# A change to a kernel

A Trainium2 kernel in raw Bass. Each change is traced through the code before it is run; then its result is given, and at the end why.

## The inputs

The reference program's inputs, by name, type and shape:

~~~text
L0_attn_x: float32 [4, 1024, 512]
L0_attn_qkv_w: float32 [1536, 512]
L0_attn_qkv_norm_w: float32 [512]
L0_attn_proj_w: float32 [512, 512]
L0_attn_proj_norm_w: float32 [512]
L0_attn_norm_w: float32 [512]
L0_attn_s: float32 [16]
L0_ffn_w_gate: float32 [2048, 512]
L0_ffn_w_up: float32 [2048, 512]
L0_ffn_w_down: float32 [512, 2048]
~~~

## The kernel

This version passes the check below. Parts that the changes do not touch are left out, as marked.

~~~python
import numpy as np
import concourse.bass as bass
from concourse import mybir
F32, F16, U32, I32 = mybir.dt.float32, mybir.dt.float16, mybir.dt.uint32, mybir.dt.int32
ALU = mybir.AluOpType
ACT = mybir.ActivationFunctionType
AX = mybir.AxisListType
P = 128
D = 512
KT = D // P
HEADS, HD = 16, 32
HPG = P // HD
GROUPS = HEADS // HPG
BATCH, SEQ = 4, 1024
TOK = BATCH * SEQ
BLK = 512
TPB = BLK // P
BPB = SEQ // BLK
NBLK = TOK // BLK
HALF = 2 * P
HID = 2048
HT = HID // P
NQ = 4
HPQ = HT // NQ
STEPS = 2 * GROUPS
LN_EPS, RMS_EPS, OUT_EPS = 1e-5, float(np.finfo(np.float32).eps), 1e-6
MAGIC = 1.5 * 2.0 ** 23
LEAST = 1e-12
X_SCALE = 2.0 ** 10
H_SCALE = 2.0 ** 9
QKV_SCALE = 2.0 ** -4
SCORE_SCALE = 2.0 ** -20
QL_SCALE = 2.0 ** -24
OUT_UNIT = 2.0 ** 32
class Count:
    def __init__(self, nc, name, per, before=0):
        self.sem, self.per, self.before = nc.alloc_semaphore(name), per, before
    def at(self, blk, k):
        if isinstance(blk, int):
            return self.before + self.per * blk + k
        return blk * self.per + (self.before + k)
def schedule():
    tiles = [[(kind, h) for h in range(HPQ * q, HPQ * (q + 1)) for kind in ("G", "U")] for q in range(NQ)]
    down = [[("D", q, c) for c in range(TPB)] for q in range(NQ)]
    def mix(q):
        return [x for n in range(TPB) for x in (*tiles[q][2 * n:2 * n + 2], down[q - 1][n])]
    fill = iter(tiles[0] + mix(1) + mix(2) + tiles[3] + down[2] + down[3])
    def f(n=1):
        return [next(fill) for _ in range(n)]
    seq = [("V", 0), ("V", 1), ("Q", 0), ("K", 0)]
    for s in range(STEPS):
        after = s == GROUPS
# ... lines 53 to 64 left out
    seq += f() + [("PJ", 3)] + f() + [("TH", 2), ("TH", 3)] + f()
    assert not list(fill)
    return seq
SEQUENCE = schedule()
FIRST_TILES = [("ST", 0), ("TX", 0), ("TX", 1), ("TH", 0), ("TH", 1),
               ("ST", 1), ("TX", 2), ("TX", 3), ("TH", 2), ("TH", 3)]
Y_ADDS = [it for it in SEQUENCE if it[0] in ("D", "PJ")]
POOLED = [it for it in SEQUENCE if it[0] in ("V", "Q", "K", "KT", "KV", "ZT", "PJ", "TX", "TH", "D")]
N_SHARED = 4
assert len(POOLED) % N_SHARED == 0
def build(nc, x, qkv_t, proj_t, gate_t, up_t, down_t, qn_w, on_w, pn_w, s_row, s_part, out):
    def sb(name, shape, dt):
        return nc.alloc_sbuf_tensor(name, shape, dt)
    wg = [sb(f"wg_{n}", [P, KT, HID], F16) for n in ("hi", "lo")]
    wu = [sb(f"wu_{n}", [P, KT, HID], F16) for n in ("hi", "lo")]
    wd = [sb(f"wd_{n}", [P, HT, D], F16) for n in ("hi", "lo")]
    wq = sb("wq", [P, KT, 3 * D], F16)
    wp = sb("wp", [P, KT, D], F16)
    arena = sb("arena", [P, 8192], F32)
    gated = [[arena[:, 2048 * b + 1024 * n:2048 * b + 1024 * (n + 1)].bitcast(F16)
              .rearrange("p (t n) -> p t n", t=HPQ) for n in range(2)] for b in range(2)]
    y = arena[:, 4096:6144].rearrange("p (c n) -> p c n", c=TPB)
# ... lines 87 to 92 left out
    xin = sb("xin", [P, 2, D], F32)
# ... lines 94 to 100 left out
    state = sb("state", [P, 2, GROUPS, P], F32)
# ... lines 102 to 106 left out
    mask = sb("mask", [P, HEADS, P], F32)
    lam_q = sb("lam_q", [P, GROUPS, P], F32)
    lam_k = sb("lam_k", [P, GROUPS, P], F32)
    diag = sb("diag", [P, P], F32)
    qn_b = sb("qn_b", [P, D], F32)
    on2_b = sb("on2_b", [P, D], F32)
    op_b = sb("op_b", [P, D], F32)
    ident = sb("ident", [P, P], F32)
    sr = sb("sr", [P, HEADS], F32)
    sp = sb("sp", [P, GROUPS], F32)
    head = sb("head", [P, 5, HEADS], F32)
    part = sb("part", [P, 6, GROUPS], F32)
    pm = sb("pm", [P, 16], F32)
    am = sb("am", [P, 16], F32)
    p2 = sb("p2", [P, 16], F32)
    ip = sb("ip", [P, 16], F32)
    ws = sb("ws", [P, 16], F32)
    sgate = sb("sgate", [P, NQ], F32)
    cu = sb("cu", [P, NQ], F32)
    cd = sb("cd", [P, NQ], F32)
    beta = sb("beta", [P, 16], F32)
    st6 = sb("st6", [P, 2, 6], F32)
    idle = sb("idle", [P, 1], F32)
    mv = sb("mv", [P, 2, 2], F32)
    var_ab = sb("var_ab", [P, 3, 2], F32)
    rs = sb("rs", [P, 2, 2], F32)
    mhalf = sb("mhalf", [P, 4], F32)
    nrm = sb("nrm", [P, 5, 2], F32)
    banks = [nc.alloc_psum_tensor(f"bank{n}", [P, 512], F32) for n in range(8)]
    b_gate, b_up, b_sc, b_o = banks[0], banks[1], banks[2], banks[3]
    shared = banks[4:8]
    def bank_of(it):
        return shared[POOLED.index(it) % N_SHARED]
    C = lambda name, per, before=0: Count(nc, name, per, before)
# ... lines 141 to 146 left out
    ve = {k: C("dve_" + k, n, b) for k, n, b in (
        ("V", 4, 0), ("Q", 8, 1), ("K", 8, 1), ("KT", 8, 1), ("KVM", 8, 1), ("S1", 8, 0), ("S2", 8, 0),
        ("SM", 16, 1), ("SL", 16, 0), ("OUT", 8, 1), ("SUM", 4, 1), ("U", 2, 0), ("ZN", 4, 0), ("Z", 4, 1),
        ("Y", 20, 21), ("XN", 4, 4), ("H", 4, 4), ("TX", 4, 4), ("TH", 4, 4), ("VAR", 2, 2),
        ("GT", 16, 1), ("GL", 16, 1), ("CHAIN", 12, 12))}
    po = {k: C("pool_" + k, n, b) for k, n, b in (("RS", 2, 2), ("R", 2, 0))}
    ld_x = [C(f"ld_x{n}", 32, 32) for n in range(2)]
    ld_y, st_y = C("ld_y", 16), C("st_y", 64, 16)
    def sem(name):
        return nc.alloc_semaphore(name)
    ld_tab, ld_proj, ld_rows = sem("ld_tab"), sem("ld_proj"), sem("ld_rows")
    ld_qkv = [sem(f"ld_qkv{n}") for n in range(KT)]
    ld_piece = [sem(f"ld_piece{n}") for n in range(3)]
    s_ident, s_iota, s_set, s_exp, s_mask, s_tab = (sem(n) for n in (
        "ident", "iota", "set", "exp", "masked", "tables"))
    s_pro, s_sum, s_tern, s_red, s_all, s_scale, s_whi, s_wlo, s_ones, s_ffn = (sem(n) for n in (
        "pro_chain", "beta_sum", "ternary", "piece_max", "piece_allmax", "piece_scale", "piece_hi",
        "piece_lo", "beta_total", "ffn_ready"))
    pieces = [(kind, q) for q in range(NQ) for kind in ("gate", "up", "down")]
    dram = {"gate": gate_t, "up": up_t, "down": down_t}
    def slot(n):
        return arena[:, 2048 * (n % 3):2048 * (n % 3 + 1)].rearrange("p (k n) -> p k n", k=4)
    def piece_parts(n):
        kind, q = pieces[n]
        if kind == "down":
            return [w[:, HPQ * q:HPQ * (q + 1), :] for w in wd]
        return [w[:, :, 512 * q:512 * (q + 1)] for w in (wg if kind == "gate" else wu)]
    def shared_free(it, blk, executed):
        order = [i for i in POOLED if i in executed]
        n, at = order.index(it), bank_of(it)
        for back in range(1, len(order) + 1):
            other = order[n - back]
            if bank_of(other) is at:
                wrapped = n - back < 0
                break
        if wrapped and isinstance(blk, int):
            return None
        cnt, k = {"D": lambda: (ve["Y"], Y_ADDS.index(other) + 1), "PJ": lambda: (ve["Y"], Y_ADDS.index(other) + 1),
                  "ZT": lambda: (ve["Z"], other[1] + 1), "KV": lambda: (ve["KVM"], other[1] + 1),
                  }.get(other[0], lambda: (ve[other[0]], other[1] + 1))()
        return cnt.sem, cnt.at(blk, k - (cnt.per if wrapped else 0))
    def tensor_item(e, it, blk, executed):
        kind = it[0]
        if kind in ("NA", "NR", "ST"):
            return
        if kind in ("V", "Q", "K", "KT", "KV", "ZT", "PJ", "TX", "TH", "D"):
            free = shared_free(it, blk, executed)
            if free:
                e.wait_ge(*free)
            bank = bank_of(it)
        def products(dst, lhs, rhs, start=True, stop=True):
            for n, (a, b) in enumerate(zip(lhs, rhs)):
                last = e.matmul(dst, a, b, start=start and n == 0, stop=stop and n == len(lhs) - 1)
            return last
# ... lines 201 to 206 left out
        elif kind in ("Q", "K"):
# ... lines 208 to 219 left out
            last.then_inc(pe["KT"].sem, 1)
# ... lines 221 to 230 left out
            e.wait_ge(ve["KT"].sem, ve["KT"].at(blk, s + 1))
# ... lines 232 to 265 left out
        elif kind in ("TX", "TH"):
# ... lines 267 to 272 left out
        elif kind in ("G", "U"):
            h = it[1]
            if (kind, h) == ("G", 0):
                e.wait_ge(ve["TX"].sem, ve["TX"].at(blk, 0))
                e.wait_ge(s_ffn, NQ)
            t = slice(P * h, P * (h + 1))
            w, bank, free = (wg, b_gate, ac["SILU"]) if kind == "G" else (wu, b_up, ve["GT"])
            e.wait_ge(free.sem, free.at(blk, h))
            products(bank[:, :], [w[n][:, k, t] for k in range(KT) for n in (0, 0, 1)],
                     [xt[n][:, k, :] for k in range(KT) for n in (0, 1, 0)]).then_inc(pe[kind].sem, 1)
        elif kind == "D":
            _, q, c = it
            e.wait_ge(ve["GL"].sem, ve["GL"].at(blk, HPQ * (q + 1)))
            g, t = gated[q % 2], slice(P * c, P * (c + 1))
            products(bank[:, :], [g[n][:, i, t] for i in range(HPQ) for n in (0, 0, 1)],
                     [wd[n][:, HPQ * q + i, :] for i in range(HPQ) for n in (0, 1, 0)]).then_inc(pe["D"].sem, 1)
    def scalar_item(e, it, blk):
        kind = it[0]
# ... lines 291 to 304 left out
            e.wait_ge(pe["KT"].sem, pe["KT"].at(blk, it[1] + 1))
            e.activation(kt[0][:, :], bank_of(it)[:, 0:HALF], ACT.Copy).then_inc(ac["KT"].sem, 1)
# ... lines 307 to 321 left out
        elif kind in ("TX", "TH"):
# ... lines 323 to 330 left out
            e.wait_ge(pe["G"].sem, pe["G"].at(blk, h + 1))
            e.wait_ge(ve["GL"].sem, ve["GL"].at(blk, h))
# ... lines 333 to 336 left out
            e.wait_ge(ve["GT"].sem, ve["GT"].at(blk, h + 1))
            e.activation(gated[q % 2][0][:, h % HPQ, :], sg[:, :], ACT.Copy).then_inc(ac["GH"].sem, 1)
    chain = [0]
    def vector_item(e, it, blk):
        kind = it[0]
        def lo(dst, src, scale, hi, ready, k):
            e.wait_ge(ready.sem, ready.at(blk, k))
            if scale == 1.0:
                return e.tensor_tensor(dst, src, hi, ALU.subtract)
            return e.scalar_tensor_tensor(out=dst, in0=src, scalar=scale, in1=hi, op0=ALU.mult, op1=ALU.subtract)
        def link(ins):
            chain[0] += 1
            ins.then_inc(ve["CHAIN"].sem, 1)
            e.wait_ge(ve["CHAIN"].sem, ve["CHAIN"].at(blk, chain[0]))
# ... lines 351 to 374 left out
            lo(kt[1][:, :], bank_of(it)[:, 0:HALF], 1.0, kt[0][:, :], ac["KT"], s + 1).then_inc(ve["KT"].sem, 1)
# ... lines 376 to 394 left out
                                   in1=kvm[:, 1, :], op0=ALU.mult, op1=ALU.add).then_inc(ve["S2"].sem, 1)
# ... lines 396 to 417 left out
                                   op0=ALU.mult, op1=ALU.add).then_inc(ve["U"].sem, 1)
# ... lines 419 to 426 left out
        elif kind in ("PJ", "D"):
# ... lines 428 to 467 left out
            e.wait_ge(pe["U"].sem, pe["U"].at(blk, h + 1))
            e.wait_ge(ac["SILU"].sem, ac["SILU"].at(blk, h + 1))
            e.scalar_tensor_tensor(out=sg[:, :], in0=b_up[:, :], scalar=cu[:, q:q + 1], in1=sg[:, :],
                                   op0=ALU.mult, op1=ALU.mult).then_inc(ve["GT"].sem, 1)
            lo(gated[q % 2][1][:, h % HPQ, :], sg[:, :], 1.0, gated[q % 2][0][:, h % HPQ, :], ac["GH"], h + 1)\
                .then_inc(ve["GL"].sem, 1)
    def pool_item(e, it, blk):
        if it[0] == "ST":
            e.wait_ge(ve["VAR"].sem, ve["VAR"].at(blk, it[1] + 1))
            e.tensor_tensor(rs[:, :, :], var_ab[:, 0:2, :], mhalf[:, :].rearrange("p (a b) -> p a b", a=2), ALU.pow)\
                .then_inc(po["RS"].sem, 1)
        elif it[0] == "NR":
            e.wait_ge(ve["U"].sem, ve["U"].at(blk, it[1] + 1))
            e.tensor_tensor(nrm[:, 4, :], nrm[:, 3, :], mhalf[:, 0:2], ALU.pow).then_inc(po["R"].sem, 1)
    def load_x(e, blk, row, c):
        if not (isinstance(blk, int) and c < 2):
            e.wait_ge(pe["TH"].sem, pe["TH"].at(blk, c - 1))
        src = x[bass.ds(row + P * c, P), :] if not isinstance(row, int) else x[row + P * c:row + P * (c + 1), :]
        e.dma_start(xin[:, c % 2, :], src).then_inc(ld_x[c % 2].sem, 16)
    def blocks(e, body, batch=None):
        with e.Fori(0, BATCH) as b:
            if batch:
                batch()
            with e.Fori(0, BPB) as hb:
                body(b * BPB + hb)
    with nc.Block() as block:
        @block.sync
        def _(e):
            e.sem_inc(st_y.sem, st_y.before)
            for c in range(2):
                load_x(e, -1, 0, c)
            for c in range(KT):
                e.dma_start(arena[:, 1536 * c:1536 * (c + 1)], qkv_t[:, 1536 * c:1536 * (c + 1)]).then_inc(ld_qkv[c], 16)
            e.dma_start(arena[:, 6144:8192], proj_t).then_inc(ld_proj, 16)
            for c in range(2, TPB):
                load_x(e, -1, 0, c)
            for n, (kind, q) in enumerate(pieces):
                if n < 3:
                    e.wait_ge(s_tern, KT)
                else:
                    e.wait_ge(s_wlo, n - 2)
                e.dma_start(slot(n), dram[kind][q, :, :, :]).then_inc(ld_piece[n % 3], 16)
            e.wait_ge(s_wlo, len(pieces))
            def body(blk):
                e.wait_ge(st_y.sem, st_y.at(blk, 0))
                e.dma_start(y[:, :, :], x[bass.ds(blk * BLK, BLK), :].rearrange("(c p) n -> p c n", p=P))\
                    .then_inc(ld_y.sem, 16)
                ahead = (blk + 1) % NBLK * BLK
                for c in range(TPB):
                    load_x(e, blk, ahead, c)
                for c in range(TPB):
                    k = max(n for n, it in enumerate(Y_ADDS) if it[-1] == c) + 1
                    e.wait_ge(ve["Y"].sem, ve["Y"].at(blk, k))
                    e.dma_start(out[bass.ds(blk * BLK + P * c, P), :], y[:, c, :]).then_inc(st_y.sem, 16)
            blocks(e, body)
            e.wait_ge(st_y.sem, st_y.at(NBLK, 0))
        @block.gpsimd
        def _(e):
            e.memset(ident[:, :], 0.0).then_inc(s_ident, 1)
            e.wait_ge(s_ident, 1)
            e.affine_select(out=ident[:, :], in_=ident[:, :], compare_op=ALU.not_equal, fill=1.0, base=0,
                            pattern=[[-1, P]], channel_multiplier=1).then_inc(s_ident, 1)
            e.memset(mhalf[:, :], -0.5).then_inc(s_ident, 1)
            e.iota(sm[:, 0, :].bitcast(I32), [[1, P]], base=0, channel_multiplier=-1).then_inc(s_iota, 1)
            e.iota(sm[:, 1, :].bitcast(I32), [[1, P]], base=0, channel_multiplier=0).then_inc(s_iota, 1)
            e.wait_ge(s_ident, 3)
            for it in FIRST_TILES[:5]:
                pool_item(e, it, -1)
            e.wait_ge(s_exp, 1)
            e.affine_select(out=mask[:, :, :], in_=mask[:, :, :], compare_op=ALU.is_ge, fill=0.0, base=0,
                            pattern=[[0, HEADS], [1, P]], channel_multiplier=-1).then_inc(s_mask, 1)
            for it in FIRST_TILES[5:]:
                pool_item(e, it, -1)
            for n in range(len(pieces)):
                e.wait_ge(s_red, n + 1)
                e.partition_all_reduce(am[:, n:n + 1], pm[:, n:n + 1], P, bass.bass_isa.ReduceOp.max).then_inc(s_all, 1)
            def body(blk):
                for it in SEQUENCE:
                    pool_item(e, it, blk)
            blocks(e, body)
        @block.scalar
        def _(e):
            e.sem_inc(ac["SILU"].sem, ac["SILU"].before)
            for dst, src in ((sr[:, :], s_row.partition_broadcast(P)), (sp[:, :], s_part)):
                e.dma_start(dst, src).then_inc(ld_tab, 16)
            for dst, src in ((qn_b[:, :], qn_w), (on2_b[:, :], on_w), (op_b[:, :], pn_w)):
                e.dma_start(dst, src.partition_broadcast(P)).then_inc(ld_rows, 16)
            e.wait_ge(s_set, 2)
            for h in range(HEADS):
                last = e.activation(mask[:, h, :], ramp_diff, ACT.Exp, scale=head[:, 0, h:h + 1],
                                    bias=head[:, 1, h:h + 1])
            last.then_inc(s_exp, 1)
            for j in range(GROUPS):
                e.activation(lam_q[:, j, :], ramp, ACT.Exp, scale=part[:, 0, j:j + 1], bias=part[:, 1, j:j + 1])
                e.activation(lam_k[:, j, :], ramp_back, ACT.Exp, scale=part[:, 0, j:j + 1], bias=part[:, 2, j:j + 1])
            e.activation(head[:, 2, :], head[:, 1, :], ACT.Exp, scale=-1.0)
            e.activation(part[:, 4, :], part[:, 0, :], ACT.Exp, scale=float(P))
            e.activation(part[:, 5, :], part[:, 2, :], ACT.Exp, scale=-1.0).then_inc(s_exp, 1)
            for it in FIRST_TILES:
                scalar_item(e, it, -1)
            for n in range(len(pieces)):
                e.wait_ge(s_scale, n + 1)
                e.activation(piece_parts(n)[0], slot(n), ACT.Copy, scale=ws[:, n:n + 1]).then_inc(s_whi, 1)
            def body(blk):
                for it in SEQUENCE:
                    scalar_item(e, it, blk)
            blocks(e, body)
        @block.tensor
        def _(e):
            e.sem_inc(pe["ZT"].sem, pe["ZT"].before)
            e.wait_ge(s_ident, 2)
            for it in FIRST_TILES[:5]:
                tensor_item(e, it, -1, FIRST_TILES)
            for n in range(2):
                e.wait_ge(s_sum, n + 1)
                e.matmul(b_gate[:, n:n + 1] if n == 0 else b_up[:, 0:1], state[:, 0, 0, :], beta[:, n:n + 1],
                         start=True, stop=True).then_inc(s_ones, 1)
            for it in FIRST_TILES[5:]:
                tensor_item(e, it, -1, FIRST_TILES)
            e.wait_ge(s_tab, 1)
            def body(blk):
                for it in SEQUENCE:
                    tensor_item(e, it, blk, SEQUENCE)
            blocks(e, body)
        @block.vector
        def _(e):
            done = [0]
            def link(ins):
                done[0] += 1
                ins.then_inc(s_pro, 1)
                e.wait_ge(s_pro, done[0])
# ... lines 599 to 604 left out
                e.memset(diag[r, r], 1.0)
            for name in ("Q", "K", "KT", "KVM", "SM", "OUT", "SUM", "Z", "Y", "GT", "GL"):
                e.sem_inc(ve[name].sem, ve[name].before)
            e.wait_ge(ld_tab, 32)
            e.tensor_scalar(head[:, 0, :], sr[:, :], -1.0, None, ALU.mult)
            e.tensor_scalar(part[:, 0, :], sp[:, :], -1.0, None, ALU.mult)
            e.tensor_scalar(head[:, 1, :], sr[:, :], 0.0, float(P - 1), ALU.min, ALU.mult)
# ... lines 612 to 614 left out
            e.tensor_scalar(ramp_diff, sm[:, 0, :].bitcast(I32), 0.0, None, ALU.max)
            e.tensor_scalar(ramp_back, sm[:, 1, :].bitcast(I32), -1.0, float(P), ALU.mult, ALU.add)
            e.tensor_copy(ramp, sm[:, 1, :].bitcast(I32)).then_inc(s_set, 1)
            e.wait_ge(ld_rows, 48)
            e.tensor_reduce(am[:, 12:13], qn_b[:, :], axis=AX.X, op=ALU.max, apply_absolute_value=True)
            link(e.tensor_reduce(am[:, 13:14], op_b[:, :], axis=AX.X, op=ALU.max, apply_absolute_value=True))
            def power(a, b):
                link(e.tensor_scalar(am[:, a:b], am[:, a:b], LEAST, None, ALU.max))
                link(e.tensor_scalar(p2[:, a:b].bitcast(U32), am[:, a:b].bitcast(U32), 0x7F800000, None, ALU.bitwise_and))
                link(e.reciprocal(ip[:, a:b], p2[:, a:b]))
            power(12, 14)
            link(e.tensor_scalar(qn_b[:, :], qn_b[:, :], ip[:, 12:13], H_SCALE, ALU.mult, ALU.mult))
            for it in FIRST_TILES[:5]:
                vector_item(e, it, -1)
            link(e.tensor_tensor(op_b[:, :], op_b[:, :], on2_b[:, :], ALU.mult))
            e.tensor_scalar(op_b[:, :], op_b[:, :], ip[:, 13:14], H_SCALE, ALU.mult, ALU.mult)
            e.tensor_tensor(on2_b[:, :], on2_b[:, :], on2_b[:, :], ALU.mult)
            for c in range(KT):
                e.wait_ge(ld_qkv[c], 16)
                last = e.tensor_reduce(beta[:, 12 + c:13 + c], arena[:, 1536 * c:1536 * (c + 1)], axis=AX.X,
                                       op=ALU.add, apply_absolute_value=True)
            link(last)
            e.tensor_reduce(beta[:, 0:1], beta[:, 12:16], axis=AX.X, op=ALU.add).then_inc(s_sum, 1)
            e.wait_ge(ld_proj, 16)
            e.tensor_reduce(beta[:, 1:2], arena[:, 6144:8192], axis=AX.X, op=ALU.add,
                            apply_absolute_value=True).then_inc(s_sum, 1)
            e.wait_ge(s_ones, 2)
            link(e.tensor_scalar(beta[:, 2:3], b_gate[:, 0:1], 1.0 / (3 * D * D), 1e-5, ALU.mult, ALU.max))
            link(e.tensor_scalar(beta[:, 3:4], b_up[:, 0:1], 1.0 / (D * D), 1e-5, ALU.mult, ALU.max))
            link(e.reciprocal(beta[:, 4:6], beta[:, 2:4]))
            for a in range(KT + 1):
                lo_, hi_ = (1536 * a, 1536 * (a + 1)) if a < KT else (6144, 8192)
                w, sc = arena[:, lo_:hi_], beta[:, 4:5] if a < KT else beta[:, 5:6]
                dst = wq[:, a, :] if a < KT else wp[:, :, :].rearrange("p k n -> p (k n)")
                link(e.tensor_scalar(w, w, sc, MAGIC, ALU.mult, ALU.add))
                link(e.tensor_scalar(w, w, -MAGIC, 1.0, ALU.add, ALU.min))
                e.tensor_scalar(dst, w, -1.0, None, ALU.max).then_inc(s_tern, 1)
            link(e.tensor_scalar(beta[:, 6:7], beta[:, 2:3], p2[:, 12:13], 1.0 / H_SCALE, ALU.mult, ALU.mult))
            e.tensor_scalar(beta[:, 8:9], beta[:, 3:4], p2[:, 13:14], 1.0 / H_SCALE, ALU.mult, ALU.mult)
            link(e.tensor_scalar(beta[:, 7:8], beta[:, 6:7], beta[:, 6:7], OUT_UNIT * HD ** -0.5, ALU.mult, ALU.mult))
            e.wait_ge(s_exp, 2)
            link(e.tensor_scalar(head[:, 3, :], head[:, 2, :], beta[:, 6:7], beta[:, 7:8], ALU.mult, ALU.mult))
            e.tensor_scalar(lam_q[:, :, :], lam_q[:, :, :], QL_SCALE, None, ALU.mult)
            e.tensor_scalar(lam_k[:, :, :], lam_k[:, :, :], QKV_SCALE, None, ALU.mult)
            e.wait_ge(s_mask, 1)
            e.tensor_scalar(mask[:, :, :], mask[:, :, :], SCORE_SCALE, None, ALU.mult).then_inc(s_tab, 1)
            for it in FIRST_TILES[5:]:
                vector_item(e, it, -1)
            for n in range(len(pieces) + 1):
                if n < len(pieces):
                    e.wait_ge(ld_piece[n % 3], 16 * (n // 3 + 1))
                    e.tensor_reduce(pm[:, n:n + 1], slot(n), axis=AX.XY, op=ALU.max,
                                    apply_absolute_value=True).then_inc(s_red, 1)
                if n:
                    m = n - 1
                    e.wait_ge(s_all, m + 1)
                    power(m, m + 1)
                    e.tensor_scalar(ws[:, m:m + 1], ip[:, m:m + 1], 2.0 ** 14, None, ALU.mult).then_inc(s_scale, 1)
                    e.wait_ge(s_scale, m + 1)
                    hi_part, lo_part = piece_parts(m)
                    e.wait_ge(s_whi, m + 1)
                    e.scalar_tensor_tensor(out=lo_part, in0=slot(m), scalar=ws[:, m:m + 1], in1=hi_part,
                                           op0=ALU.mult, op1=ALU.subtract).then_inc(s_wlo, 1)
            for q in range(NQ):
                g, u, d = 3 * q, 3 * q + 1, 3 * q + 2
                last = e.tensor_scalar(sgate[:, q:q + 1], p2[:, g:g + 1], 2.0 ** -24, None, ALU.mult)
                if q == 0:
                    last.then_inc(ve["CHAIN"].sem, 2)
                e.tensor_scalar(cu[:, q:q + 1], ip[:, g:g + 1], 2.0 ** -29, None, ALU.mult)
                link(e.tensor_scalar(cd[:, q:q + 1], p2[:, g:g + 1], p2[:, u:u + 1], 2.0 ** -9, ALU.mult, ALU.mult))
                e.tensor_scalar(cd[:, q:q + 1], cd[:, q:q + 1], p2[:, d:d + 1], None, ALU.mult).then_inc(s_ffn, 1)
            e.wait_ge(s_ffn, NQ)
            def body(blk):
                chain[0] = 0
                for it in SEQUENCE:
                    vector_item(e, it, blk)
                assert chain[0] == ve["CHAIN"].per
            blocks(e, body, lambda: e.memset(state[:, 0, :, :], 0.0))
def kernel(L0_attn_x, L0_attn_qkv_w, L0_attn_qkv_norm_w, L0_attn_proj_w, L0_attn_proj_norm_w,
           L0_attn_norm_w, L0_attn_s, L0_ffn_w_gate, L0_ffn_w_up, L0_ffn_w_down):
    import concourse.bacc as bacc
    from concourse.bass_utils import run_bass_kernel_spmd
    def a(t):
        return np.asarray(t)
    hidden = lambda w: a(w).T.reshape(KT, P, NQ, HID // NQ).transpose(2, 1, 0, 3)
    arrays = {
        "x": a(L0_attn_x).reshape(TOK, D),
        "qkv_t": a(L0_attn_qkv_w).T.reshape(KT, P, 3 * D).transpose(1, 0, 2).reshape(P, KT * 3 * D),
        "proj_t": a(L0_attn_proj_w).T.reshape(KT, P, D).transpose(1, 0, 2).reshape(P, KT * D),
        "gate_t": hidden(L0_ffn_w_gate),
        "up_t": hidden(L0_ffn_w_up),
        "down_t": a(L0_ffn_w_down).T.reshape(NQ, HPQ, P, D).transpose(0, 2, 1, 3),
        "qn_w": a(L0_attn_qkv_norm_w), "on_w": a(L0_attn_norm_w), "pn_w": a(L0_attn_proj_norm_w),
        "s_row": a(L0_attn_s),
        "s_part": np.repeat(a(L0_attn_s).reshape(GROUPS, HPG).T, HD, axis=0),
    }
    arrays = {n: np.ascontiguousarray(t) for n, t in arrays.items()}
    nc = bacc.Bacc("TRN2", target_bir_lowering=False, num_devices=1)
    aps = [nc.dram_tensor(n, t.shape, mybir.dt.from_np(t.dtype), kind="ExternalInput").ap() for n, t in arrays.items()]
    out = nc.dram_tensor("out", (TOK, D), F32, kind="ExternalOutput").ap()
    build(nc, *aps, out)
    r = run_bass_kernel_spmd(nc, [arrays], core_ids=[0])
    return r.results[0]["out"].reshape(BATCH, SEQ, D)
~~~

## The check

Each version is built for the chip and then run in the instruction-level simulator with its race detector on. The run must end, and the outputs must be finite and agree with the reference within bounds. A version can fail by a data race, a semaphore race, a deadlock, NaN or inf, wrong values, a read of memory that it has not written, or a refusal by the build. The simulator fills memory that was never written with NaN and refuses most reads of bytes that still belong to an earlier tile.

## Change 1, to the kernel above

~~~diff
--- before.py
+++ after.py
@@ -23,6 +23,7 @@
 NQ = 4
 HPQ = HT // NQ
 STEPS = 2 * GROUPS
+SMALL = 276
 LN_EPS, RMS_EPS, OUT_EPS = 1e-5, float(np.finfo(np.float32).eps), 1e-6
 MAGIC = 1.5 * 2.0 ** 23
 LEAST = 1e-12
@@ -65,7 +66,31 @@
     seq += f() + [("PJ", 3)] + f() + [("TH", 2), ("TH", 3)] + f()
     assert not list(fill)
     return seq
+def with_weights(seq):
+    out, n = [], 0
+    parts = [("WA", 0)] + [x for i in range(len(PIECES)) for x in
+                           (("WB", i), *([("WA", i + 1)] if i + 1 < len(PIECES) else []), ("WC", i))]
+    early = parts.index(("WC", 1)) + 1
+    fills = 0
+    for it in seq:
+        if it == ("G", 0):
+            out += parts[:early]
+            n = early
+        if it[0] in ("G", "U", "D"):
+            fills += 1
+            want = min(len(parts), early + (fills * (len(parts) - early) + WEIGHT_FILLS - 1) // WEIGHT_FILLS)
+            out += parts[n:want]
+            n = max(n, want)
+        out.append(it)
+    for q in range(NQ):
+        for kind, it in (("gate", ("G", HPQ * q)), ("up", ("U", HPQ * q)), ("down", ("D", q, 0))):
+            assert out.index(("WC", PIECES.index((kind, q)))) < out.index(it), (kind, q)
+    return out
 SEQUENCE = schedule()
+PIECES = [("gate", 0), ("up", 0), ("gate", 1), ("up", 1), ("down", 0), ("gate", 2), ("up", 2), ("down", 1),
+          ("gate", 3), ("up", 3), ("down", 2), ("down", 3)]
+WEIGHT_FILLS = 36
+SEQUENCE_0 = with_weights(SEQUENCE)
 FIRST_TILES = [("ST", 0), ("TX", 0), ("TX", 1), ("TH", 0), ("TH", 1),
                ("ST", 1), ("TX", 2), ("TX", 3), ("TH", 2), ("TH", 3)]
 Y_ADDS = [it for it in SEQUENCE if it[0] in ("D", "PJ")]
@@ -80,6 +105,7 @@
     wd = [sb(f"wd_{n}", [P, HT, D], F16) for n in ("hi", "lo")]
     wq = sb("wq", [P, KT, 3 * D], F16)
     wp = sb("wp", [P, KT, D], F16)
+    stage = sb("stage", [P, 2, 4, 512], F32)
     arena = sb("arena", [P, 8192], F32)
     gated = [[arena[:, 2048 * b + 1024 * n:2048 * b + 1024 * (n + 1)].bitcast(F16)
               .rearrange("p (t n) -> p t n", t=HPQ) for n in range(2)] for b in range(2)]
@@ -112,26 +138,34 @@
     on2_b = sb("on2_b", [P, D], F32)
     op_b = sb("op_b", [P, D], F32)
     ident = sb("ident", [P, P], F32)
-    sr = sb("sr", [P, HEADS], F32)
-    sp = sb("sp", [P, GROUPS], F32)
-    head = sb("head", [P, 5, HEADS], F32)
-    part = sb("part", [P, 6, GROUPS], F32)
-    pm = sb("pm", [P, 16], F32)
-    am = sb("am", [P, 16], F32)
-    p2 = sb("p2", [P, 16], F32)
-    ip = sb("ip", [P, 16], F32)
-    ws = sb("ws", [P, 16], F32)
-    sgate = sb("sgate", [P, NQ], F32)
-    cu = sb("cu", [P, NQ], F32)
-    cd = sb("cd", [P, NQ], F32)
-    beta = sb("beta", [P, 16], F32)
-    st6 = sb("st6", [P, 2, 6], F32)
-    idle = sb("idle", [P, 1], F32)
-    mv = sb("mv", [P, 2, 2], F32)
-    var_ab = sb("var_ab", [P, 3, 2], F32)
-    rs = sb("rs", [P, 2, 2], F32)
-    mhalf = sb("mhalf", [P, 4], F32)
-    nrm = sb("nrm", [P, 5, 2], F32)
+    small, used = sb("small", [P, SMALL], F32), [0]
+    def table(*shape):
+        start = used[0]
+        used[0] += int(np.prod(shape))
+        assert used[0] <= SMALL
+        flat = small[:, start:used[0]]
+        return flat if len(shape) == 1 else flat.rearrange("p (a b) -> p a b", a=shape[0])
+    sr = table(HEADS)
+    sp = table(GROUPS)
+    head = table(4, HEADS)
+    part = table(6, GROUPS)
+    pm = table(16)
+    am = table(16)
+    p2 = table(16)
+    ip = table(16)
+    ws = table(16)
+    sgate = table(NQ)
+    cu = table(NQ)
+    cd = table(NQ)
+    keep = table(2, NBLK)
+    beta = table(16)
+    st6 = table(2, 6)
+    idle = table(1)
+    mv = table(2, 2)
+    var_ab = table(3, 2)
+    rs = table(2, 2)
+    mhalf = table(4)
+    nrm = table(5, 2)
     banks = [nc.alloc_psum_tensor(f"bank{n}", [P, 512], F32) for n in range(8)]
     b_gate, b_up, b_sc, b_o = banks[0], banks[1], banks[2], banks[3]
     shared = banks[4:8]
@@ -148,29 +182,31 @@
         ("V", 4, 0), ("Q", 8, 1), ("K", 8, 1), ("KT", 8, 1), ("KVM", 8, 1), ("S1", 8, 0), ("S2", 8, 0),
         ("SM", 16, 1), ("SL", 16, 0), ("OUT", 8, 1), ("SUM", 4, 1), ("U", 2, 0), ("ZN", 4, 0), ("Z", 4, 1),
         ("Y", 20, 21), ("XN", 4, 4), ("H", 4, 4), ("TX", 4, 4), ("TH", 4, 4), ("VAR", 2, 2),
-        ("GT", 16, 1), ("GL", 16, 1), ("CHAIN", 12, 12))}
+        ("GT", 16, 1), ("GL", 16, 1), ("CHAIN", 12, 12), ("KEEP", 1, 0))}
     po = {k: C("pool_" + k, n, b) for k, n, b in (("RS", 2, 2), ("R", 2, 0))}
     ld_x = [C(f"ld_x{n}", 32, 32) for n in range(2)]
     ld_y, st_y = C("ld_y", 16), C("st_y", 64, 16)
     def sem(name):
         return nc.alloc_semaphore(name)
-    ld_tab, ld_proj, ld_rows = sem("ld_tab"), sem("ld_proj"), sem("ld_rows")
+    ld_qn, ld_on = sem("ld_qn"), sem("ld_on")
+    ld_tab, ld_proj = sem("ld_tab"), sem("ld_proj")
     ld_qkv = [sem(f"ld_qkv{n}") for n in range(KT)]
-    ld_piece = [sem(f"ld_piece{n}") for n in range(3)]
+    ld_piece = [sem(f"ld_piece{n}") for n in range(2)]
     s_ident, s_iota, s_set, s_exp, s_mask, s_tab = (sem(n) for n in (
         "ident", "iota", "set", "exp", "masked", "tables"))
-    s_pro, s_sum, s_tern, s_red, s_all, s_scale, s_whi, s_wlo, s_ones, s_ffn = (sem(n) for n in (
+    s_pro, s_sum, s_tern, s_red, s_all, s_scale, s_whi, s_wlo, s_ones, s_abs, s_clip = (sem(n) for n in (
         "pro_chain", "beta_sum", "ternary", "piece_max", "piece_allmax", "piece_scale", "piece_hi",
-        "piece_lo", "beta_total", "ffn_ready"))
-    pieces = [(kind, q) for q in range(NQ) for kind in ("gate", "up", "down")]
+        "piece_lo", "beta_total", "beta_part", "clipped"))
     dram = {"gate": gate_t, "up": up_t, "down": down_t}
     def slot(n):
-        return arena[:, 2048 * (n % 3):2048 * (n % 3 + 1)].rearrange("p (k n) -> p k n", k=4)
+        return stage[:, n % 2, :, :]
     def piece_parts(n):
-        kind, q = pieces[n]
+        kind, q = PIECES[n]
         if kind == "down":
             return [w[:, HPQ * q:HPQ * (q + 1), :] for w in wd]
         return [w[:, :, 512 * q:512 * (q + 1)] for w in (wg if kind == "gate" else wu)]
+    def ahead(blk):
+        return isinstance(blk, int) and blk < 0
     def shared_free(it, blk, executed):
         order = [i for i in POOLED if i in executed]
         n, at = order.index(it), bank_of(it)
@@ -179,7 +215,7 @@
             if bank_of(other) is at:
                 wrapped = n - back < 0
                 break
-        if wrapped and isinstance(blk, int):
+        if wrapped and ahead(blk):
             return None
         cnt, k = {"D": lambda: (ve["Y"], Y_ADDS.index(other) + 1), "PJ": lambda: (ve["Y"], Y_ADDS.index(other) + 1),
                   "ZT": lambda: (ve["Z"], other[1] + 1), "KV": lambda: (ve["KVM"], other[1] + 1),
@@ -187,8 +223,6 @@
         return cnt.sem, cnt.at(blk, k - (cnt.per if wrapped else 0))
     def tensor_item(e, it, blk, executed):
         kind = it[0]
-        if kind in ("NA", "NR", "ST"):
-            return
         if kind in ("V", "Q", "K", "KT", "KV", "ZT", "PJ", "TX", "TH", "D"):
             free = shared_free(it, blk, executed)
             if free:
@@ -274,7 +308,8 @@
             h = it[1]
             if (kind, h) == ("G", 0):
                 e.wait_ge(ve["TX"].sem, ve["TX"].at(blk, 0))
-                e.wait_ge(s_ffn, NQ)
+            if h % HPQ == 0:
+                e.wait_ge(s_wlo, PIECES.index(("gate" if kind == "G" else "up", h // HPQ)) + 1)
             t = slice(P * h, P * (h + 1))
             w, bank, free = (wg, b_gate, ac["SILU"]) if kind == "G" else (wu, b_up, ve["GT"])
             e.wait_ge(free.sem, free.at(blk, h))
@@ -283,6 +318,8 @@
         elif kind == "D":
             _, q, c = it
             e.wait_ge(ve["GL"].sem, ve["GL"].at(blk, HPQ * (q + 1)))
+            if c == 0:
+                e.wait_ge(s_wlo, PIECES.index(("down", q)) + 1)
             g, t = gated[q % 2], slice(P * c, P * (c + 1))
             products(bank[:, :], [g[n][:, i, t] for i in range(HPQ) for n in (0, 0, 1)],
                      [wd[n][:, HPQ * q + i, :] for i in range(HPQ) for n in (0, 1, 0)]).then_inc(pe["D"].sem, 1)
@@ -479,46 +516,54 @@
         elif it[0] == "NR":
             e.wait_ge(ve["U"].sem, ve["U"].at(blk, it[1] + 1))
             e.tensor_tensor(nrm[:, 4, :], nrm[:, 3, :], mhalf[:, 0:2], ALU.pow).then_inc(po["R"].sem, 1)
+    def rows(start, n):
+        return slice(start, start + n) if isinstance(start, int) else bass.ds(start, n)
     def load_x(e, blk, row, c):
-        if not (isinstance(blk, int) and c < 2):
+        if not (ahead(blk) and c < 2):
             e.wait_ge(pe["TH"].sem, pe["TH"].at(blk, c - 1))
-        src = x[bass.ds(row + P * c, P), :] if not isinstance(row, int) else x[row + P * c:row + P * (c + 1), :]
-        e.dma_start(xin[:, c % 2, :], src).then_inc(ld_x[c % 2].sem, 16)
-    def blocks(e, body, batch=None):
-        with e.Fori(0, BATCH) as b:
-            if batch:
-                batch()
-            with e.Fori(0, BPB) as hb:
-                body(b * BPB + hb)
+        e.dma_start(xin[:, c % 2, :], x[rows(row + P * c, P), :]).then_inc(ld_x[c % 2].sem, 16)
+    def blocks(e, body, first=1):
+        for blk in range(first):
+            body(blk)
+        with e.Fori(first, NBLK) as blk:
+            body(blk)
     with nc.Block() as block:
         @block.sync
         def _(e):
             e.sem_inc(st_y.sem, st_y.before)
             for c in range(2):
                 load_x(e, -1, 0, c)
+            e.dma_start(qn_b[:, :], qn_w.partition_broadcast(P)).then_inc(ld_qn, 16)
             for c in range(KT):
                 e.dma_start(arena[:, 1536 * c:1536 * (c + 1)], qkv_t[:, 1536 * c:1536 * (c + 1)]).then_inc(ld_qkv[c], 16)
             e.dma_start(arena[:, 6144:8192], proj_t).then_inc(ld_proj, 16)
             for c in range(2, TPB):
                 load_x(e, -1, 0, c)
-            for n, (kind, q) in enumerate(pieces):
-                if n < 3:
+            e.dma_start(on2_b[:, :], on_w.partition_broadcast(P)).then_inc(ld_on, 16)
+            e.dma_start(op_b[:, :], pn_w.partition_broadcast(P)).then_inc(ld_on, 16)
+            def load_piece(n):
+                kind, q = PIECES[n]
+                if n >= 2:
+                    e.wait_ge(s_wlo, n - 1)
+                e.dma_start(slot(n), dram[kind][q, :, :, :]).then_inc(ld_piece[n % 2], 16)
+            for n in range(2):
+                load_piece(n)
+            def body(blk):
+                if isinstance(blk, int):
                     e.wait_ge(s_tern, KT)
-                else:
-                    e.wait_ge(s_wlo, n - 2)
-                e.dma_start(slot(n), dram[kind][q, :, :, :]).then_inc(ld_piece[n % 3], 16)
-            e.wait_ge(s_wlo, len(pieces))
-            def body(blk):
                 e.wait_ge(st_y.sem, st_y.at(blk, 0))
-                e.dma_start(y[:, :, :], x[bass.ds(blk * BLK, BLK), :].rearrange("(c p) n -> p c n", p=P))\
+                e.dma_start(y[:, :, :], x[rows(blk * BLK, BLK), :].rearrange("(c p) n -> p c n", p=P))\
                     .then_inc(ld_y.sem, 16)
-                ahead = (blk + 1) % NBLK * BLK
+                if isinstance(blk, int):
+                    for n in range(2, len(PIECES)):
+                        load_piece(n)
+                row = (blk + 1) % NBLK * BLK
                 for c in range(TPB):
-                    load_x(e, blk, ahead, c)
+                    load_x(e, blk, row, c)
                 for c in range(TPB):
                     k = max(n for n, it in enumerate(Y_ADDS) if it[-1] == c) + 1
                     e.wait_ge(ve["Y"].sem, ve["Y"].at(blk, k))
-                    e.dma_start(out[bass.ds(blk * BLK + P * c, P), :], y[:, c, :]).then_inc(st_y.sem, 16)
+                    e.dma_start(out[rows(blk * BLK + P * c, P), :], y[:, c, :]).then_inc(st_y.sem, 16)
             blocks(e, body)
             e.wait_ge(st_y.sem, st_y.at(NBLK, 0))
         @block.gpsimd
@@ -538,11 +583,13 @@
                             pattern=[[0, HEADS], [1, P]], channel_multiplier=-1).then_inc(s_mask, 1)
             for it in FIRST_TILES[5:]:
                 pool_item(e, it, -1)
-            for n in range(len(pieces)):
-                e.wait_ge(s_red, n + 1)
-                e.partition_all_reduce(am[:, n:n + 1], pm[:, n:n + 1], P, bass.bass_isa.ReduceOp.max).then_inc(s_all, 1)
             def body(blk):
-                for it in SEQUENCE:
+                for it in SEQUENCE_0 if isinstance(blk, int) else SEQUENCE:
+                    if it[0] == "WA":
+                        n = it[1]
+                        e.wait_ge(s_red, n + 1)
+                        e.partition_all_reduce(am[:, n:n + 1], pm[:, n:n + 1], P, bass.bass_isa.ReduceOp.max)\
+                            .then_inc(s_all, 1)
                     pool_item(e, it, blk)
             blocks(e, body)
         @block.scalar
@@ -550,8 +597,6 @@
             e.sem_inc(ac["SILU"].sem, ac["SILU"].before)
             for dst, src in ((sr[:, :], s_row.partition_broadcast(P)), (sp[:, :], s_part)):
                 e.dma_start(dst, src).then_inc(ld_tab, 16)
-            for dst, src in ((qn_b[:, :], qn_w), (on2_b[:, :], on_w), (op_b[:, :], pn_w)):
-                e.dma_start(dst, src.partition_broadcast(P)).then_inc(ld_rows, 16)
             e.wait_ge(s_set, 2)
             for h in range(HEADS):
                 last = e.activation(mask[:, h, :], ramp_diff, ACT.Exp, scale=head[:, 0, h:h + 1],
@@ -563,13 +608,32 @@
             e.activation(head[:, 2, :], head[:, 1, :], ACT.Exp, scale=-1.0)
             e.activation(part[:, 4, :], part[:, 0, :], ACT.Exp, scale=float(P))
             e.activation(part[:, 5, :], part[:, 2, :], ACT.Exp, scale=-1.0).then_inc(s_exp, 1)
-            for it in FIRST_TILES:
+            for it in FIRST_TILES[:5]:
                 scalar_item(e, it, -1)
-            for n in range(len(pieces)):
-                e.wait_ge(s_scale, n + 1)
-                e.activation(piece_parts(n)[0], slot(n), ACT.Copy, scale=ws[:, n:n + 1]).then_inc(s_whi, 1)
+            for c in range(KT + 1):
+                e.wait_ge(ld_qkv[c] if c < KT else ld_proj, 16)
+                a, n = (1536 * c, 1536) if c < KT else (6144, 2048)
+                dst = wq[:, c, :] if c < KT else wp[:, :, :].rearrange("p k n -> p (k n)")
+                e.activation(dst, arena[:, a:a + n], ACT.Abs, accum_out=beta[:, 12 + c:13 + c] if c < KT else beta[:, 1:2])\
+                    .then_inc(s_abs, 1)
+            e.wait_ge(s_exp, 2)
+            e.activation(lam_q[:, :, :], lam_q[:, :, :], ACT.Copy, scale=QL_SCALE)
+            e.activation(lam_k[:, :, :], lam_k[:, :, :], ACT.Copy, scale=QKV_SCALE)
+            e.wait_ge(s_mask, 1)
+            e.activation(mask[:, :, :], mask[:, :, :], ACT.Copy, scale=SCORE_SCALE).then_inc(s_tab, 1)
+            for c in range(KT + 1):
+                e.wait_ge(s_clip, c + 1)
+                a, n = (1536 * c, 1536) if c < KT else (6144, 2048)
+                dst = wq[:, c, :] if c < KT else wp[:, :, :].rearrange("p k n -> p (k n)")
+                e.activation(dst, arena[:, a:a + n], ACT.Copy, bias=-MAGIC).then_inc(s_tern, 1)
+            for it in FIRST_TILES[5:]:
+                scalar_item(e, it, -1)
             def body(blk):
-                for it in SEQUENCE:
+                for it in SEQUENCE_0 if isinstance(blk, int) else SEQUENCE:
+                    if it[0] == "WB":
+                        n = it[1]
+                        e.wait_ge(s_scale, n + 1)
+                        e.activation(piece_parts(n)[0], slot(n), ACT.Copy, scale=ws[:, n:n + 1]).then_inc(s_whi, 1)
                     scalar_item(e, it, blk)
             blocks(e, body)
         @block.tensor
@@ -579,16 +643,17 @@
             for it in FIRST_TILES[:5]:
                 tensor_item(e, it, -1, FIRST_TILES)
             for n in range(2):
-                e.wait_ge(s_sum, n + 1)
+                e.wait_ge(*((s_sum, 1) if n == 0 else (s_abs, KT + 1)))
                 e.matmul(b_gate[:, n:n + 1] if n == 0 else b_up[:, 0:1], state[:, 0, 0, :], beta[:, n:n + 1],
                          start=True, stop=True).then_inc(s_ones, 1)
             for it in FIRST_TILES[5:]:
                 tensor_item(e, it, -1, FIRST_TILES)
             e.wait_ge(s_tab, 1)
+            e.wait_ge(s_tern, KT + 1)
             def body(blk):
                 for it in SEQUENCE:
                     tensor_item(e, it, blk, SEQUENCE)
-            blocks(e, body)
+            blocks(e, body, first=0)
         @block.vector
         def _(e):
             done = [0]
@@ -605,6 +670,7 @@
                 e.memset(diag[r, r], 1.0)
             for name in ("Q", "K", "KT", "KVM", "SM", "OUT", "SUM", "Z", "Y", "GT", "GL"):
                 e.sem_inc(ve[name].sem, ve[name].before)
+            vector_item(e, FIRST_TILES[0], -1)
             e.wait_ge(ld_tab, 32)
             e.tensor_scalar(head[:, 0, :], sr[:, :], -1.0, None, ALU.mult)
             e.tensor_scalar(part[:, 0, :], sp[:, :], -1.0, None, ALU.mult)
@@ -615,81 +681,86 @@
             e.tensor_scalar(ramp_diff, sm[:, 0, :].bitcast(I32), 0.0, None, ALU.max)
             e.tensor_scalar(ramp_back, sm[:, 1, :].bitcast(I32), -1.0, float(P), ALU.mult, ALU.add)
             e.tensor_copy(ramp, sm[:, 1, :].bitcast(I32)).then_inc(s_set, 1)
-            e.wait_ge(ld_rows, 48)
-            e.tensor_reduce(am[:, 12:13], qn_b[:, :], axis=AX.X, op=ALU.max, apply_absolute_value=True)
-            link(e.tensor_reduce(am[:, 13:14], op_b[:, :], axis=AX.X, op=ALU.max, apply_absolute_value=True))
             def power(a, b):
                 link(e.tensor_scalar(am[:, a:b], am[:, a:b], LEAST, None, ALU.max))
                 link(e.tensor_scalar(p2[:, a:b].bitcast(U32), am[:, a:b].bitcast(U32), 0x7F800000, None, ALU.bitwise_and))
                 link(e.reciprocal(ip[:, a:b], p2[:, a:b]))
-            power(12, 14)
+            e.wait_ge(ld_qn, 16)
+            link(e.tensor_reduce(am[:, 12:13], qn_b[:, :], axis=AX.X, op=ALU.max, apply_absolute_value=True))
+            power(12, 13)
             link(e.tensor_scalar(qn_b[:, :], qn_b[:, :], ip[:, 12:13], H_SCALE, ALU.mult, ALU.mult))
-            for it in FIRST_TILES[:5]:
+            for it in FIRST_TILES[1:5]:
                 vector_item(e, it, -1)
-            link(e.tensor_tensor(op_b[:, :], op_b[:, :], on2_b[:, :], ALU.mult))
-            e.tensor_scalar(op_b[:, :], op_b[:, :], ip[:, 13:14], H_SCALE, ALU.mult, ALU.mult)
-            e.tensor_tensor(on2_b[:, :], on2_b[:, :], on2_b[:, :], ALU.mult)
-            for c in range(KT):
-                e.wait_ge(ld_qkv[c], 16)
-                last = e.tensor_reduce(beta[:, 12 + c:13 + c], arena[:, 1536 * c:1536 * (c + 1)], axis=AX.X,
-                                       op=ALU.add, apply_absolute_value=True)
-            link(last)
+            e.wait_ge(s_abs, KT)
             e.tensor_reduce(beta[:, 0:1], beta[:, 12:16], axis=AX.X, op=ALU.add).then_inc(s_sum, 1)
-            e.wait_ge(ld_proj, 16)
-            e.tensor_reduce(beta[:, 1:2], arena[:, 6144:8192], axis=AX.X, op=ALU.add,
-                            apply_absolute_value=True).then_inc(s_sum, 1)
             e.wait_ge(s_ones, 2)
             link(e.tensor_scalar(beta[:, 2:3], b_gate[:, 0:1], 1.0 / (3 * D * D), 1e-5, ALU.mult, ALU.max))
             link(e.tensor_scalar(beta[:, 3:4], b_up[:, 0:1], 1.0 / (D * D), 1e-5, ALU.mult, ALU.max))
             link(e.reciprocal(beta[:, 4:6], beta[:, 2:4]))
-            for a in range(KT + 1):
-                lo_, hi_ = (1536 * a, 1536 * (a + 1)) if a < KT else (6144, 8192)
-                w, sc = arena[:, lo_:hi_], beta[:, 4:5] if a < KT else beta[:, 5:6]
-                dst = wq[:, a, :] if a < KT else wp[:, :, :].rearrange("p k n -> p (k n)")
+            for c in range(KT + 1):
+                a, n = (1536 * c, 1536) if c < KT else (6144, 2048)
+                w, sc = arena[:, a:a + n], beta[:, 4:5] if c < KT else beta[:, 5:6]
                 link(e.tensor_scalar(w, w, sc, MAGIC, ALU.mult, ALU.add))
-                link(e.tensor_scalar(w, w, -MAGIC, 1.0, ALU.add, ALU.min))
-                e.tensor_scalar(dst, w, -1.0, None, ALU.max).then_inc(s_tern, 1)
+                e.tensor_scalar(w, w, MAGIC + 1.0, MAGIC - 1.0, ALU.min, ALU.max).then_inc(s_clip, 1)
+            for it in FIRST_TILES[5:]:
+                vector_item(e, it, -1)
+            e.sem_inc(ve["CHAIN"].sem, ve["CHAIN"].before - chain[0])
+            e.wait_ge(ld_on, 32)
+            link(e.tensor_reduce(am[:, 13:14], op_b[:, :], axis=AX.X, op=ALU.max, apply_absolute_value=True))
+            power(13, 14)
+            link(e.tensor_tensor(op_b[:, :], op_b[:, :], on2_b[:, :], ALU.mult))
+            e.tensor_scalar(op_b[:, :], op_b[:, :], ip[:, 13:14], H_SCALE, ALU.mult, ALU.mult)
+            e.tensor_tensor(on2_b[:, :], on2_b[:, :], on2_b[:, :], ALU.mult)
             link(e.tensor_scalar(beta[:, 6:7], beta[:, 2:3], p2[:, 12:13], 1.0 / H_SCALE, ALU.mult, ALU.mult))
             e.tensor_scalar(beta[:, 8:9], beta[:, 3:4], p2[:, 13:14], 1.0 / H_SCALE, ALU.mult, ALU.mult)
             link(e.tensor_scalar(beta[:, 7:8], beta[:, 6:7], beta[:, 6:7], OUT_UNIT * HD ** -0.5, ALU.mult, ALU.mult))
             e.wait_ge(s_exp, 2)
-            link(e.tensor_scalar(head[:, 3, :], head[:, 2, :], beta[:, 6:7], beta[:, 7:8], ALU.mult, ALU.mult))
-            e.tensor_scalar(lam_q[:, :, :], lam_q[:, :, :], QL_SCALE, None, ALU.mult)
-            e.tensor_scalar(lam_k[:, :, :], lam_k[:, :, :], QKV_SCALE, None, ALU.mult)
-            e.wait_ge(s_mask, 1)
-            e.tensor_scalar(mask[:, :, :], mask[:, :, :], SCORE_SCALE, None, ALU.mult).then_inc(s_tab, 1)
-            for it in FIRST_TILES[5:]:
-                vector_item(e, it, -1)
-            for n in range(len(pieces) + 1):
-                if n < len(pieces):
-                    e.wait_ge(ld_piece[n % 3], 16 * (n // 3 + 1))
+            e.tensor_scalar(head[:, 3, :], head[:, 2, :], beta[:, 6:7], beta[:, 7:8], ALU.mult, ALU.mult)
+            for n in range(NBLK):
+                bound = 0.0 if n % BPB == 0 else float(np.finfo(np.float32).max)
+                e.memset(keep[:, 0, n:n + 1], -bound)
+                e.memset(keep[:, 1, n:n + 1], bound)
+            link(e.memset(state[:, 0, :, :], 0.0))
+            def weights(it):
+                n = it[1]
+                kind, q = PIECES[n]
+                if it[0] == "WA":
+                    e.wait_ge(ld_piece[n % 2], 16 * (n // 2 + 1))
                     e.tensor_reduce(pm[:, n:n + 1], slot(n), axis=AX.XY, op=ALU.max,
                                     apply_absolute_value=True).then_inc(s_red, 1)
-                if n:
-                    m = n - 1
-                    e.wait_ge(s_all, m + 1)
-                    power(m, m + 1)
-                    e.tensor_scalar(ws[:, m:m + 1], ip[:, m:m + 1], 2.0 ** 14, None, ALU.mult).then_inc(s_scale, 1)
-                    e.wait_ge(s_scale, m + 1)
-                    hi_part, lo_part = piece_parts(m)
-                    e.wait_ge(s_whi, m + 1)
-                    e.scalar_tensor_tensor(out=lo_part, in0=slot(m), scalar=ws[:, m:m + 1], in1=hi_part,
+                elif it[0] == "WB":
+                    e.wait_ge(s_all, n + 1)
+                    power(n, n + 1)
+                    if kind == "gate":
+                        e.tensor_scalar(sgate[:, q:q + 1], p2[:, n:n + 1], 2.0 ** -24, None, ALU.mult)
+                        e.tensor_scalar(cu[:, q:q + 1], ip[:, n:n + 1], 2.0 ** -29, None, ALU.mult)
+                    if kind == "down":
+                        g, u = PIECES.index(("gate", q)), PIECES.index(("up", q))
+                        link(e.tensor_scalar(cd[:, q:q + 1], p2[:, g:g + 1], p2[:, u:u + 1], None, ALU.mult))
+                        e.tensor_scalar(cd[:, q:q + 1], cd[:, q:q + 1], p2[:, n:n + 1], 2.0 ** -9, ALU.mult, ALU.mult)
+                    e.tensor_scalar(ws[:, n:n + 1], ip[:, n:n + 1], 2.0 ** 14, None, ALU.mult).then_inc(s_scale, 1)
+                else:
+                    e.wait_ge(s_scale, n + 1)
+                    e.wait_ge(s_whi, n + 1)
+                    hi_part, lo_part = piece_parts(n)
+                    e.scalar_tensor_tensor(out=lo_part, in0=slot(n), scalar=ws[:, n:n + 1], in1=hi_part,
                                            op0=ALU.mult, op1=ALU.subtract).then_inc(s_wlo, 1)
-            for q in range(NQ):
-                g, u, d = 3 * q, 3 * q + 1, 3 * q + 2
-                last = e.tensor_scalar(sgate[:, q:q + 1], p2[:, g:g + 1], 2.0 ** -24, None, ALU.mult)
-                if q == 0:
-                    last.then_inc(ve["CHAIN"].sem, 2)
-                e.tensor_scalar(cu[:, q:q + 1], ip[:, g:g + 1], 2.0 ** -29, None, ALU.mult)
-                link(e.tensor_scalar(cd[:, q:q + 1], p2[:, g:g + 1], p2[:, u:u + 1], 2.0 ** -9, ALU.mult, ALU.mult))
-                e.tensor_scalar(cd[:, q:q + 1], cd[:, q:q + 1], p2[:, d:d + 1], None, ALU.mult).then_inc(s_ffn, 1)
-            e.wait_ge(s_ffn, NQ)
             def body(blk):
                 chain[0] = 0
-                for it in SEQUENCE:
-                    vector_item(e, it, blk)
+                if not isinstance(blk, int):
+                    e.wait_ge(ve["S2"].sem, ve["S2"].at(blk, 0))
+                    e.tensor_scalar(state[:, 0, :, :].rearrange("p j n -> p (j n)"),
+                                    state[:, 0, :, :].rearrange("p j n -> p (j n)"),
+                                    keep[:, 0, bass.ds(blk, 1)], keep[:, 1, bass.ds(blk, 1)], ALU.max, ALU.min)\
+                        .then_inc(ve["KEEP"].sem, 1)
+                    e.wait_ge(ve["KEEP"].sem, ve["KEEP"].at(blk, 0))
+                for it in SEQUENCE_0 if isinstance(blk, int) else SEQUENCE:
+                    if it[0] in ("WA", "WB", "WC"):
+                        weights(it)
+                    else:
+                        vector_item(e, it, blk)
                 assert chain[0] == ve["CHAIN"].per
-            blocks(e, body, lambda: e.memset(state[:, 0, :, :], 0.0))
+            blocks(e, body)
 def kernel(L0_attn_x, L0_attn_qkv_w, L0_attn_qkv_norm_w, L0_attn_proj_w, L0_attn_proj_norm_w,
            L0_attn_norm_w, L0_attn_s, L0_ffn_w_gate, L0_ffn_w_up, L0_ffn_w_down):
     import concourse.bacc as bacc
@@ -709,7 +780,7 @@
         "s_part": np.repeat(a(L0_attn_s).reshape(GROUPS, HPG).T, HD, axis=0),
     }
     arrays = {n: np.ascontiguousarray(t) for n, t in arrays.items()}
-    nc = bacc.Bacc("TRN2", target_bir_lowering=False, num_devices=1)
+    nc = bacc.Bacc("TRN2", target_bir_lowering=False, num_devices=1, dynamic_dma_scratch_size=64)
     aps = [nc.dram_tensor(n, t.shape, mybir.dt.from_np(t.dtype), kind="ExternalInput").ap() for n, t in arrays.items()]
     out = nc.dram_tensor("out", (TOK, D), F32, kind="ExternalOutput").ap()
     build(nc, *aps, out)
~~~

### Trace

1. Hunks in order.
- `SMALL`, `with_weights`, `PIECES`, `WEIGHT_FILLS`, `SEQUENCE_0`: weight steps WA/WB/WC are interleaved into block 0.
- `stage`: a new 16384 B per partition.
- Small tables become slices of `small`; `head` goes from 5 rows to 4; `keep` is new.
- Semaphores: `KEEP`, `ld_qn`, `ld_on`, `s_abs`, `s_clip` are added; `ld_rows` and `s_ffn` go; `ld_piece` has two members.
- `slot(n)` moves from the arena to `stage[:, n % 2]`. `ahead` replaces the int test in `shared_free` and `load_x`.
- `tensor_item`: the early return is removed; `s_wlo` waits come per piece.
- `blocks`: block 0 is unrolled, then `Fori(1, NBLK)`; the tensor queue loops from 0.
- Sync, pool, scalar, tensor and vector prologues are reordered. Abs sums, the ternary write and the table scales move to the scalar engine. State is reset through `keep`.
- `dynamic_dma_scratch_size=64`.

2. `with_weights`. `parts` is WA0, WB0, WA1, WC0, WB1, WA2, WC1, …, WB11, WC11: 36 entries. `early` = 7. Before fill f, the placed count is 7 + ceil(29f/36). WC i sits at index 3i+3 (WC11 at 35).
- Piece 4 (down 0) needs 16 placed: f = 10, and D(0,0) is fill 11.
- Piece 7 (down 1) needs 25: f = 22, and D(1,0) is fill 23.
- Piece 6 (up 2) needs 22: f = 18, used at fill 22.
- Piece 9 needs 31: f = 29, used at fill 34.
- Piece 11 needs 36: f = 35, used at fill 45.

The asserts hold. `PIECES` and `WEIGHT_FILLS` are bound before the call.

3. Staging. `load_piece(n)` waits `s_wlo` ≥ n-1, which is WC(n-2), the last reader of that slot. The scalar read is covered because WC waits `s_whi`. For n = 2: WA2 is index 5 and WC0 is index 3, so the vector queue does not wait on itself. For n = 11: it needs WC9 at index 30, and WA11 is at index 32. `ld_piece[n % 2]` is waited at 16*(n//2+1); its second load is issued only after the first was consumed, so two loads never share a count.

4. Is there a cycle over the weight steps? Vector WA raises `s_red`; pool WA raises `s_all`; vector WB raises `s_scale`; scalar WB raises `s_whi`; vector WC raises `s_wlo`. All queues follow the same list, and each wait names the same or an earlier entry. The tensor queue waits `s_wlo` for the piece it uses. No cycle among these.

5. Sync in block 0 loads pieces 2 to 11 before any `load_x` for block 1, so those loads need `s_wlo` ≥ 10, reached by fill 29. Could an `ST` or `TX` of the next block stand before fill 29 and wait on `ld_x`? That would stop the vector queue short of WC9. The loop in `schedule` that places them is left out. The printed end puts `("TH", 2), ("TH", 3)` before the very last fill, and `xt` is read by every G/U up to fill 40, so TX must come late. ST could come earlier. Open, with the printed lines leaning against it.

6. Arena reuse. `y` is columns 4096 to 6144, in qkv chunks 2 and 3. Sync waits `s_tern` ≥ 4, raised after the scalar read of chunk 3, which itself follows `s_clip`. Proj occupies 6144 to 8192; tensor waits `s_tern` ≥ 5 before block 0. `gated` is filled only after G/U matmuls, behind that wait. Lines 87 to 92 may alias the arena and are left out.

7. Ternary values. `w*sc + MAGIC` rounds to an integer offset; the clip to `MAGIC ± 1.0` is exact at spacing 1 in [2^23, 2^24); Copy with `bias=-MAGIC` gives -1, 0 or 1. The Trainium skill states that ACTIVATE computes func(scale*in+bias) in fp32 with one rounding, and that its accumulator adds the fp32 results, so the F16 scratch output does not round the sum. `wq` holds magnitudes first; the second write is ordered through `s_abs`, `s_ones` and `s_clip`.

8. Prologue order. Vector: ST 0, tables, `s_set`, `ld_qn`, TX/TH, `s_abs` 4, `s_sum`, `s_ones` 2, clips, `FIRST_TILES[5:]`, `ld_on`. Scalar: `s_set`, exps, `FIRST_TILES[:5]`, abs, `s_mask`, `s_clip`, `FIRST_TILES[5:]`. Pool reaches `affine_select` after ST 0, and `s_exp` is already raised by then. Tensor waits `s_sum` 1 then `s_abs` 5. The first `load_x` calls have no wait, and c = 2 and 3 are loaded before the sync queue enters its body. No circle. The removed `ld_rows` wait is replaced by `ld_qn` 16 before `qn_b` and `ld_on` 32 before `op_b` and `on2_b`.

9. `CHAIN`: before = 12 and per = 12. The old code added 2 by hand, so the first tiles made 10 links; `before - chain[0]` is again 2. Block 0 then waits 12+k. `power` inside `weights` uses the outer `link` on `s_pro`, so the final assert still counts 12.

10. `ahead`. For block 0, `load_x` with c = 0 waits at(0, -1) = 3 when before = 4, matching the loop formula. `shared_free` sees only -1 or a loop value, since tensor uses `first=0`. `Count.at` gives the same number for integer 0. Any other int test in left-out lines cannot be checked.

11. Reset of `state`. In block 1, `KEEP` goes to 1 and at(1,0) = 1; in block 7 it is 7. For n even, bounds are -0.0 and 0.0, giving zero; for odd n, ±max leaves finite values unchanged. Could another engine still read `state[:, 0]`, or read it too soon? The old `memset` stood at the same queue place, without any wait, and each later reader had to be ordered behind vector work; the new write adds an S2 wait and a KEEP wait. The ones matmul finished at `s_ones` 2, before the new memset. Two pointer scalars share F32, as the Trainium skill requires. They sit at a loop-register offset (`bass.ds(blk, 1)`), a new use on a compute operand; the skill does not forbid it.

12. `small`: 16+4+64+24+5*16+12+16+16+12+1+4+6+4+4+10 = 273, within 276. Printed `head` rows stop at 3. `sgate` and `cu` are written in WB before that gate's `s_wlo`; `cd` is written before its D. The product for `cd` is the same set of factors.

13. Space. 16384 B for `stage` is met by shrinking the scratch from 16 KiB to 64 B. No printed DMA is issued from gpsimd, so no descriptor ring is used. The full sum cannot be formed, with allocations left out.

14. The scale moves to the scalar engine: `lam_q`, `lam_k` and `mask` finish before `s_tab`, which tensor waits on, so readers behind Q, K and score matmuls are ordered. `head[:, 3, :]` is now written after `s_tab` could rise; the linked memset behind it orders vector readers. A scalar reader would depend on left-out lines.

15. `scalar_item` receives WA/WB/WC and must fall through, as it does already for NR and ST. The printed part shows no bare else. Tensor's chain ends in `elif kind == "D"`, so NA, NR and ST fall through.

16. Weighing: no certain fault was found. Residual risks are the position of ST against piece 11 (a hang), the space total, and the register-offset scalar (a refusal). The riskiest new access is the two-slot stage, closed by `e.wait_ge(s_wlo, n - 1)`. The forecast is that it passes.

Verdict before the run: it passes the check (chance of passing: 72 in 100).

### Result

The version passed the check.

## Why change 1 passed

A near version failed with a semaphore race:

~~~text
SemaphoreRace: DVE (I-2561) increments semaphore 172:beta_sum from 1 to 2 and is not ordered after PE (I-946)'s wait for it >= 1, which can be met by DVE (I-2559) (incremented it to 1) and also by this update: on hardware the wait may pass after either.
~~~

From that version to this one:

~~~diff
--- before.py
+++ after.py
@@ -69,7 +69,6 @@
 def with_weights(seq):
     out, n = [], 0
-    parts = [(w, i) for i in range(len(PIECES)) for w in ("WA", "WB", "WC")]
-    parts = [("WA", 0), ("WA", 1)] + [x for i in range(len(PIECES)) for x in
-                                      (("WB", i), *([("WA", i + 2)] if i + 2 < len(PIECES) else []), ("WC", i))]
+    parts = [("WA", 0)] + [x for i in range(len(PIECES)) for x in
+                           (("WB", i), *([("WA", i + 1)] if i + 1 < len(PIECES) else []), ("WC", i))]
     early = parts.index(("WC", 1)) + 1
     fills = 0
@@ -645,5 +644,5 @@
                 tensor_item(e, it, -1, FIRST_TILES)
             for n in range(2):
-                e.wait_ge(s_sum, n + 1)
+                e.wait_ge(*((s_sum, 1) if n == 0 else (s_abs, KT + 1)))
                 e.matmul(b_gate[:, n:n + 1] if n == 0 else b_up[:, 0:1], state[:, 0, 0, :], beta[:, n:n + 1],
                          start=True, stop=True).then_inc(s_ones, 1)
@@ -695,6 +694,4 @@
             e.wait_ge(s_abs, KT)
             e.tensor_reduce(beta[:, 0:1], beta[:, 12:16], axis=AX.X, op=ALU.add).then_inc(s_sum, 1)
-            e.wait_ge(s_abs, KT + 1)
-            e.sem_inc(s_sum, 1)
             e.wait_ge(s_ones, 2)
             link(e.tensor_scalar(beta[:, 2:3], b_gate[:, 0:1], 1.0 / (3 * D * D), 1e-5, ALU.mult, ALU.max))
@@ -757,5 +754,5 @@
                                     keep[:, 0, bass.ds(blk, 1)], keep[:, 1, bass.ds(blk, 1)], ALU.max, ALU.min)\
                         .then_inc(ve["KEEP"].sem, 1)
-                    e.wait_ge(ve["KEEP"].sem, ve["KEEP"].at(blk, 1))
+                    e.wait_ge(ve["KEEP"].sem, ve["KEEP"].at(blk, 0))
                 for it in SEQUENCE_0 if isinstance(blk, int) else SEQUENCE:
                     if it[0] in ("WA", "WB", "WC"):
~~~

The most fragile place is the pair of column-sum matmuls, which need `beta[:, 0:1]` and then `beta[:, 1:2]`.

In the near version the vector queue raised `s_sum` twice: by `e.tensor_reduce(beta[:, 0:1], ...).then_inc(s_sum, 1)` (likely I-2559) and, after `e.wait_ge(s_abs, KT + 1)`, by `e.sem_inc(s_sum, 1)` (likely I-2561). PE's wait for 1 (I-946) therefore had two possible sources. The message states the deciding rule: the second increment is not ordered after that wait, and, being a bare `sem_inc`, it is not ordered after the first increment either, so either increment can meet the wait. The Trainium skill's PSUM page gives the reason: the sequencer waits only for earlier engine instructions to be dispatched, so its increment can fire while the reduce is still running. The first matmul could then read an unfinished `beta[:, 0:1]`; that reading was not run.

The passing version has one increment of `s_sum`. The second matmul waits through `e.wait_ge(*((s_sum, 1) if n == 0 else (s_abs, KT + 1)))`, and the scalar engine's fifth accumulating activation raises `s_abs` itself.

The kernel before the change also raised `s_sum` twice, but both times by completion of a `tensor_reduce` on one strictly FIFO engine, so the value 1 always meant the first sum.

On a chip. No chip run of this version is shown, and a pass in the simulator leaves that open.

The trace in hindsight. The forecast was right. Step 8 names the deciding line, "Tensor waits `s_sum` 1 then `s_abs` 5", but looks there only for a circle. It never asks which increments can meet the wait.

Step 8 is false in "`s_exp` is already raised by then": vector runs `vector_item(e, FIRST_TILES[0], -1)` before the tables that raise `s_set`, and the exponentials wait for `s_set`. Pool can arrive first and simply waits at `e.wait_ge(s_exp, 1)`.

The counts in steps 2, 3, 9, 10, 11 and 12 recount correctly, 273 of 276 included. Step 13 is false in "is met by shrinking the scratch from 16 KiB to 64 B": by its own figures that frees 16320 B, 64 B fewer than `stage` takes. The pass settles, for build and simulator, the doubts on `ST` placement (5), space (13) and the register-offset scalar (11). Steps 5, 6, 10, 14 and 15 leaned partly on left-out lines.

To carry over. When one of a semaphore's increments moves from an engine instruction's completion to a bare `sem_inc`, check every wait for a lower value: the sequencer's increment can arrive before the earlier instruction on that engine has completed.
